# A change to a kernel

A Trainium2 kernel in raw Bass. Each change is traced through the code before it is run; then its result is given, and at the end why.

## The inputs

From the reference program:

~~~python
kernel_name = 'mk_seq_postln_d2_jaxref_r8_61a16f'
~~~

The reference program's inputs, by name, type and shape:

~~~text
L0_attn_hidden_states: float32 [4, 1024, 128]
L0_attn_Wq: float32 [128, 128]
L0_attn_Wk: float32 [128, 128]
L0_attn_Wv: float32 [128, 128]
L0_attn_conv_q: float32 [128, 4]
L0_attn_conv_k: float32 [128, 4]
L0_attn_conv_v: float32 [128, 4]
L0_attn_Wb: float32 [4, 128]
L0_attn_Wmix: float32 [4, 128]
L0_attn_norm_w: float32 [32]
L0_attn_Wo: float32 [128, 128]
L0_ffn_router_w: float32 [8, 128]
L0_ffn_w1: float32 [8, 256, 128]
L0_ffn_w2: float32 [8, 128, 256]
L1_attn_a_param: float32 [128]
L1_attn_w_in: float32 [8, 16, 16]
L1_attn_w_a: float32 [8, 16, 16]
L1_ffn_w1_w: float32 [512, 128]
L1_ffn_w1_s: float32 [512]
L1_ffn_w2_w: float32 [512, 128]
L1_ffn_w2_s: float32 [512]
L1_ffn_h1_w: float32 [512, 512]
L1_ffn_h1_s: float32 [512]
L1_ffn_h2_w: float32 [512, 512]
L1_ffn_h2_s: float32 [512]
L1_ffn_w3_w: float32 [128, 512]
L1_ffn_w3_s: float32 [128]
~~~

## The kernel

This version passes the check below. Parts that the changes do not touch are left out, as marked.

~~~python
from contextlib import ExitStack
import numpy as np
import concourse.bass as bass
import concourse.mybir as mybir
from concourse.alu_op_type import AluOpType as ALU
F32 = mybir.dt.float32
F32R = mybir.dt.float32r
U32 = mybir.dt.uint32
ACT = mybir.ActivationFunctionType
AX = mybir.AxisListType
B, L, D = 4, 1024, 128
NH, DK, C = 4, 32, 32
TOK = 128
NT = L // TOK
W = B * TOK
CN = TOK // C
CT = B * CN
NC = NT * CT
# ... lines 19 to 22 left out
FF = 512
FC = FF // 128
LN_EPS, RMS_EPS, L2_EPS = 1e-5, 1e-5, 1e-6
WF = 2 * FF + 2 * FC * FF + FC * 128
# ... lines 27 to 35 stand in the diff
N_CONST = C_SEL + E
V_S1, V_S2, V_HS1, V_HS2, V_S3, V_NORM, V_AP = 0, 4, 8, 12, 16, 17, 18
V_EPS, V_L2E, N_VEC = 19, 20, 21
def build(nc, io):
    ctx = ExitStack()
    with ctx:
        top = [(nc.sbuf_base + 63) // 64 * 64]
# ... lines 43 to 47 left out
        def over(name, shape, dt, at):
            return nc.alloc_sbuf_tensor_at(name, shape, dt, offset=at)
        def sb(name, shape, dt=F32):
            at = top[0]
            top[0] += cols(shape)
            return over(name, shape, dt, at)
# ... lines 54 to 84 left out
        temps = top[0]
        m1, m2, m3, m4 = (sb(n, [128, W]) for n in ("m1", "m2", "m3", "m4"))
        at_f = top[0]
        f1, f2, f3 = (sb(n, [128, W]) for n in ("f1", "f2", "f3"))
# ... lines 89 to 94 stand in the diff
        spread = sb("spread", [128, 8, NH, C])
# ... lines 96 to 125 stand in the diff
        btran = [oT[:, :], yg[:, 1, :]]
        kspread = [[spread[:, :, :, :], texp[:, :, :, :, :].rearrange("p s b h c -> p (s b) h c")],
                   [gb[:, :, :].rearrange("p s (g h c) -> p (s g) h c", h=NH, c=C),
# ... lines 129 to 139 stand in the diff
            beta_proj qkv_proj qkv_act sq_done ss_done rs_ln rs_act kq_done kt_done vt_done kexp_done gram_done
# ... lines 141 to 149 left out
        S = {n: sem(n) for n in names}
# ... lines 151 to 162 left out
        V, A, P, G = nc.vector, nc.scalar, nc.tensor, nc.gpsimd
        def rep(ap, axis, n):
            shape = list(ap.shape)
            shape[axis] = n
            return ap.broadcast_to(shape)
        def heads(n):
            return rep(cst[:, C_HEAD:C_HEAD + 128].rearrange("p (o h c) -> p o h c", o=1, h=NH), 1, n)
        def f32(ap):
            return ap.bitcast(F32)
# ... lines 172 to 174 left out
        def by_chunk(ap):
            return ap.rearrange("p (c i) -> p c i", c=CT)
        def need(eng, name, n):
            if n > 0:
                eng.wait_ge(S[name], n)
        def slot(t):
            return 1 if t % 2 == 0 or t >= LEAD else 0
        def x_slot(t):
            return 1 if t % 2 == 0 and t < LEAD else 0
        def last_in(which, t):
# ... lines 185 to 198 stand in the diff
            tails(NT - 3, NT - 2, NT - 1, NT - 4)
            dense(NT - 1, None, NT - 3)
# ... lines 201 to 206 left out
        def _(sp):
            def load_x(t):
                sp.dma_start(xt[:, :, :], io["xh"][:, bass.ds(t * B, B), :]).then_inc(S["x_in"], 16)
            def load_tb(t):
                sp.dma_start(tb[:, :, :, :].rearrange("p b n c -> p (b n) c"),
                             io["tt"][:, bass.ds(t * CT, CT), :]).then_inc(S["tb_in"], 16)
# ... lines 213 to 218 left out
            def store_out(t):
                sp.wait_ge(*after("x4", t + 1))
                sp.dma_start(io["out"][:, bass.ds(t * W, W)], f1[:, :]).then_inc(S["out_stored"], 16)
            def load_xs(t):
                need(sp, "beta_proj", t)
# ... lines 224 to 243 stand in the diff
            sp.dma_start(wsm[:, :, :], io["wsm"]).then_inc(S["w_in"], 16)
            sp.dma_start(vec[:, :], io["vec"]).then_inc(S["w_in"], 16)
# ... lines 246 to 284 stand in the diff
                    if s1 + 1 < NT:
                        for p in PIECES[s1 + 1]:
                            load_piece(p)
                    else:
                        store_tt(2)
                if l is not None:
                    store_out(l)
            schedule(sp, dense, tails)
            sp.wait_ge(*after("out_stored", 16 * NT))
        @block.tensor
        def _(pe):
# ... lines 296 to 301 left out
            def flat(ap):
                return ap.rearrange("p h c -> p (h c)")
            def beta(t):
                pe.wait_ge(S["xs_in"], 16 * t + 16)
                if t < LEAD:
                    need(pe, "bt_ready", t)
                    bk = 3
                else:
# ... lines 310 to 312 left out
                    bk = 7
# ... lines 314 to 337 left out
            def gram(t, g):
                pe.wait_ge(S["kq_done"], 2 * t + 2)
                pe.wait_ge(S["kexp_done"], 2 * t + g + 1)
                need(pe, "gram_read", 2 * (t - 1) + g + 1)
                if t >= LEAD:
# ... lines 343 to 349 stand in the diff
            beta(0)
# ... lines 351 to 367 left out
            def mean_product(n, t, src, bk):
                pe.wait_ge(S["y" + n], t + 1)
                mm(bank[bk][:, :], mean_w, src[:, :]).then_inc(S["mu" + n], 1)
            def var_product(n, t, src, bk):
                pe.wait_ge(S["sq" + n], t + 1)
# ... lines 373 to 379 stand in the diff
                           flat(pk[:, b * CN + n, SKT:SVT + 1, :]))
# ... lines 381 to 412 left out
            def down(t, e):
                pe.wait_ge(*after("lo0", E * t + e + 1))
                pe.wait_ge(*after("yg_ready", E * t + e))
                for c in range(HC):
                    if c == 1:
                        pe.wait_ge(*after("lo1", E * t + e + 1))
                    o, s = O_DN + (e * HC + c) * 128, (e % 2) * HC + c
# ... lines 420 to 426 stand in the diff
                if isinstance(m, int) and m in (0, 1):
                    pe.wait_ge(S["ws_lo"], WM // PIECE)
                    pe.wait_ge(S["rs_ln"], 2 * (LEAD + 2 + m))
# ... lines 430 to 476 left out
            def hidden(f, o, base, xh, xl, ready, done, chunks=range(FC)):
                for c, p in [(c, p) for c in chunks for p in (o, o + 1)]:
# ... lines 479 to 483 left out
                    i = mm3(bank[4 + p][:, :], wfh[:, w:w + 128], wfl[:, w:w + 128], xh[:, c, :], xl[:, c, :],
# ... lines 485 to 491 stand in the diff
                if f is not None:
                    last = f + 2 if m is not None else NT
# ... lines 494 to 573 left out
        def _(act):
# ... lines 575 to 578 left out
            def heads_in(t, m):
                s, p = slot(t), last_in(slot, t)
                act.wait_ge(S["qkv_proj"], 3 * t + m + 1)
                bk = bank[m if t < LEAD else 4 + m]
# ... lines 583 to 585 left out
                if m < 2:
                    need(act, "kq_done", 2 * p + 2)
                    need(act, "gram_done", 2 * p + 2)
                    A.activation(kq[s][m], bk[:, :], ACT.Silu).then_inc(S["qkv_act"], 1)
# ... lines 590 to 597 stand in the diff
                if t == NT - 1:
                    act.wait_ge(*after("d2", 1))
                A.activation(btanh[slot(t)], bank[3 if t < LEAD else 7][:, :], ACT.Tanh, scale=0.5).then_inc(S["bt_ready"], 1)
            def norms(t):
                s = slot(t)
                A.preload_act_table_set(LN_EXP)
                for m in range(2):
                    act.wait_ge(S["ss_done"], 2 * t + m + 1)
                    A.activation(squ[s][m], bank[4 + m][:, :], ACT.Ln, bias=l2e).then_inc(S["rs_ln"], 1)
                for m in range(2):
                    act.wait_ge(S["rs_ln"], 2 * t + m + 1)
# ... lines 609 to 618 stand in the diff
                    heads_in(t, m)
# ... lines 620 to 628 left out
            def rstd_ln(n, t, bk, dst):
                act.wait_ge(S["var" + n], t + 1)
                A.activation(dst[:, :], bank[bk][:, :], ACT.Ln, bias=eps).then_inc(S["rs" + n], 1)
# ... lines 632 to 638 stand in the diff
                            heads_in(s1, e)
                        if e == 3:
                            beta_in(s1)
                            norms(s1)
                            high_parts(s1)
                    if m is not None:
                        k = E * m + e
                        s = (e % 2) * HC
                        act.wait_ge(S["up_done"], HC * k + 1)
                        act.wait_ge(*after("lo0", k))
                        if e == 0 and f is not None:
                            act.wait_ge(S["f2_ready"], FC * f + 3)
# ... lines 651 to 657 stand in the diff
                        if e == 0 and f is not None:
                            act.wait_ge(S["f2_ready"], FC * f + 4)
                        A.activation(hf[:, 1, :], bank[5][:, :], ACT.Gelu).then_inc(S["gelu_done"], 1)
                        act.wait_ge(S["gbp_done"], k + 1)
                        act.wait_ge(*after("yg_ready", E * m + max(e - 1, 0)))
                        A.activation(gb[:, e % 2, :], bank[7][:, :], ACT.Copy).then_inc(S["gb_ready"], 1)
                    if a is not None and e == 5:
                        act.wait_ge(S["mixl_done"], a + 1)
                        act.wait_ge(*after("x1", a))
                        A.activation(a4[:, :], bank[3][:, :], ACT.Tanh, scale=0.5).then_inc(S["mix_act"], 1)
                    if f is not None and e == 3:
                        square("4", f, f1, f2)
# ... lines 670 to 684 left out
            def gelu2(f, o):
                if o < 2:
# ... lines 687 to 693 stand in the diff
                    silu(f, 0)
# ... lines 695 to 748 left out
                if A_:
                    rstd_ln("1", a, 2, a4)
                    rstd_exp("1", a, a4)
                if s1 is not None:
                    norms(s1)
                    high_parts(s1)
                if F_:
                    gelu1(f, 2)
                    gelu1(f, 3)
# ... lines 758 to 762 left out
                if A_:
                    act.wait_ge(S["tk3"], a + 1)
                    A.activation(gw[:, :, 0], gw[:, :, 1], ACT.Tanh, scale=0.5).then_inc(S["th_done"], 1)
                if M_:
                    A.preload_act_table_set(LN_EXP)
                    rstd_ln("3", m, 1, m3)
                    rstd_exp("3", m, m3)
                if F_:
                    gelu2(f, 2)
                    gelu2(f, 3)
            schedule(act, dense, tails)
        @block.gpsimd
        def _(pool):
# ... lines 776 to 778 left out
            def key_spread(t, g):
# ... lines 780 to 835 stand in the diff
                        s = (e % 2) * HC + 1
                        G.tensor_tensor(fbl[:, s, :], hf[:, 1, :], f32(fbh[:, s, :]), ALU.subtract)\
                            .then_inc(S["lo1"], 1)
                        if e:
                            pool.wait_ge(*after("yg_ready", k))
                            if e == 1:
                                pool.wait_ge(*after("d2", m))
                            else:
                                pool.wait_ge(*after("acc_ready", (E - 1) * m + e - 1))
                            G.tensor_tensor(acc[:, :], (x1 if e == 1 else acc)[:, :], yg[:, (e - 1) % 2, :], ALU.add)\
                                .then_inc(S["acc_ready"], 1)
                    if a is not None and e in (1, 3):
                        t_spread(a, e // 2 + 2)
                    if s1 is not None:
                        if e == 3:
# ... lines 851 to 859 stand in the diff
                        G.tensor_tensor(fal[:, c, :], hf[:, c % 2, :], f32(fah[:, c, :]), ALU.subtract)\
                            .then_inc(S["fa_ready"], 1)
                    for o in range(FC):
                        pool.wait_ge(S["h1_hi"], FC * f + o + 1)
# ... lines 864 to 875 stand in the diff
                if f is not None:
                    for o in range(FC):
# ... lines 878 to 885 stand in the diff
            tt, ts, stt = V.tensor_tensor, V.tensor_scalar, V.scalar_tensor_tensor
# ... lines 887 to 891 left out
            def split_x(t):
# ... lines 893 to 895 left out
                V.tensor_copy(xsh[x][:, :, :], xs[:, :, :]).then_inc(S["xt_hi"], 1)
                dve.wait_ge(S["xt_hi"], t + 1)
# ... lines 898 to 912 stand in the diff
                s = slot(t)
                dve.wait_ge(S["bt_ready"], t + 1)
                V.transpose(btran[s], btanh[s]).then_inc(S["beta_tmp"], 1)
                dve.wait_ge(S["beta_tmp"], t + 1)
# ... lines 917 to 923 stand in the diff
                c0 = t % 2 * CT + g * 8
                tt(pack[:, g * 8:(g + 1) * 8, SATT, :], bk[:, :, 1, :],
                   rep(causal.rearrange("p (o i) -> p o i", o=1), 1, 8), ALU.mult)
                tt(kkp[:, c0:c0 + 8, :], bk[:, :, 0, :],
                   rep(beta_tok[:, t * CT + g * 8:t * CT + g * 8 + 8].rearrange("p (c o) -> p c o", o=1), 2, C),
# ... lines 929 to 954 stand in the diff
                    .then_inc(S["t_ready"], 1)
            def centre_rows(w, total, name, count):
# ... lines 957 to 959 left out
                dve.wait_ge(S[name + "_mean"], count)
                tt(w, w, rep(total.rearrange("p (g o) -> p g o", o=1), 2, D), ALU.add).then_inc(S[name + "_cen"], 1)
# ... lines 962 to 969 stand in the diff
                            dve.wait_ge(S["w3_scaled"], 1)
                        i = CENTRED.index(p)
                        centre_rows(w, wsum[:, 4 * i:4 * i + 4], "ws", i + 1)
# ... lines 973 to 1005 left out
            V.tensor_copy(s3row[:, :], bank[6][:, 0:D]).then_inc(S["s3_read"], 1)
# ... lines 1007 to 1031 stand in the diff
            def scale(n, t, buf, rs, out):
# ... lines 1033 to 1040 left out
            def delta_qp(t, n):
                k = CN * t + n
                dve.wait_ge(S["m4_done"], k + 1)
                bk = bank[1][:, 0:256].rearrange("p (b s c) -> p b s c", b=B, s=2)
# ... lines 1045 to 1056 left out
            def gated(m, e):
                k = E * m + e
                dve.wait_ge(*after("dn_done", k + 1))
# ... lines 1060 to 1076 stand in the diff
                            centre_pieces(s1)
# ... lines 1078 to 1085 stand in the diff
                        dve.wait_ge(*after("gelu_done", 3 * k + 2))
# ... lines 1087 to 1091 left out
                        (delta_out if e % 2 else delta_qp)(a, e // 2)
# ... lines 1093 to 1098 stand in the diff
                        if not isinstance(x, int) or 0 <= x < NT:
# ... lines 1100 to 1108 left out
                    if a is not None and e % 2 and e < E - 1:
# ... lines 1110 to 1118 stand in the diff
                    tt(by_chunk(a3[:, :]), by_chunk(oT[:, :]), vT, ALU.subtract).then_inc(S["mix_o"], 1)
# ... lines 1120 to 1124 left out
                if m is not None:
                    gated(m, E - 1)
# ... lines 1127 to 1140 stand in the diff
                    stt(hf[:, c % 2, :], bank[5 + 2 * (c % 2)][:, :], vec[:, V_S2 + c:V_S2 + c + 1],
                        gb[:, c % 2, :], ALU.mult, ALU.mult).then_inc(S["glu_f"], 1)
# ... lines 1143 to 1159 left out
                if A_:
# ... lines 1161 to 1168 stand in the diff
                    scale("4", l, f1, f3, f1).then_inc(S["x4"], 1)
                hi1(0)
                hi1(1)
                if M_:
# ... lines 1173 to 1186 left out
                    V.tensor_copy(hst[:, :], m2[:, TOK - 1:W:TOK]).then_inc(S["hst_ready"], 1)
                    tt(m1[:, :], m2[:, :], x2[:, :], ALU.add).then_inc(S["y3"], 1)
                if s1 is not None:
# ... lines 1190 to 1196 stand in the diff
                    dve.wait_ge(S["x1_hi"], 2 * a + 1)
                    V.tensor_copy(x1h[:, :], x1[:, :]).then_inc(S["x1_hi"], 1)
# ... lines 1199 to 1233 left out
                if A_:
# ... lines 1235 to 1244 left out
                    tt(gate[:, :, :], gt2[:, :, 0, :], gt2[:, :, 1, :], ALU.add).then_inc(S["gate_ready"], 1)
                hi2(2)
# ... lines 1247 to 1255 stand in the diff
                    dve.wait_ge(S["gt_hi"], a + 1)
                    tt(gtT[32:32 + E, :], bank[3][0:E, :], f32(gtT[0:E, :]), ALU.subtract).then_inc(S["gt_ready"], 1)
            schedule(dve, dense, tails)
def _layout(a):
    f = lambda n: np.asarray(a[n], dtype=np.float32)
    T = lambda m: np.ascontiguousarray(m.T)
# ... lines 1262 to 1267 left out
    rep = lambda m: np.repeat(m, DK, axis=0).T
# ... lines 1269 to 1304 left out
def program(nc, ins):
    io = {n: nc.dram_tensor(f"in_{n}", v.shape, F32, kind="ExternalInput").ap() for n, v in ins.items()}
    io["out"] = nc.dram_tensor("out_0", (128, NT * W), F32, kind="ExternalOutput").ap()
    io["pack"] = nc.dram_tensor("pack", (128, NC, NPACK - 1, C), F32, kind="Internal").ap()
    io["tt"] = nc.dram_tensor("tt", (128, NC, C), F32, kind="Internal").ap()
# ... lines 1310 to 1319 left out
~~~

## The check

Each version is built for the chip and then run in the instruction-level simulator with its race detector on. The run must end, and the outputs must be finite and agree with the reference within bounds. A version can fail by a data race, a semaphore race, a deadlock, NaN or inf, wrong values, a read of memory that it has not written, or a refusal by the build. The simulator fills memory that was never written with NaN and refuses most reads of bytes that still belong to an earlier tile.

## Change 1, to the kernel above

~~~diff
--- before.py
+++ after.py
@@ -27,9 +27,9 @@
 WM = 2 * E * HID
 PIECE = 512
 NPIECE = (WM + WF) // PIECE
-PIECES = ((0, 1), (2, 3), (4, 5), (6, 7), (8, 9, 10), (11, 12, 13), (14, 15, 16), (17, 18))
+PIECES = ((0, 1, 2), (3, 4, 5), (6, 7), (8, 9), (10, 11, 12), (13, 14), (15, 16), (17, 18))
+PIECE_BUF = tuple(p % 2 if p < 13 else 0 for p in range(NPIECE))
 LEAD = 5
-KD = 8
 SK, SQ, SV, SATT, SKT, SVT = range(6)
 NPACK = 6
 C_ID, C_MEAN, C_HEAD, C_CAUSAL, C_EYE, C_SEL = 0, 128, 256, 384, 416, 448
@@ -89,6 +89,7 @@
         pk = sb("pk", [128, CT, NPACK, C])
         xt = sb("xt", [128, B, TOK + HALO])
         xv = xt[:, :, HALO:HALO + TOK]
+        at_xth = top[0]
         xth = sb("xth", [128, B, TOK + HALO], F32R); xtl = sb("xtl", [128, B, TOK + HALO], F32R)
         tb = sb("tb", [128, B, CN, C])
         texp = sb("texp", [128, 2, B, NH, C])
@@ -96,30 +97,33 @@
         sexp = sb("sexp", [128, B, NH, DK])
         qpc = sb("qpc", [128, B, 2, C])
         ws = [sb("ws0", [128, PIECE])]
+        tmp = sb("tmp", [128, 256])
         xs = sb("xs", [128, B, TOK + HALO])
         at_fa = top[0]
         fah = sb("fah", [128, FC, W], F32R); fal = sb("fal", [128, FC, W], F32R)
         at_fb = top[0]
         fbh = sb("fbh", [128, FC, W], F32R); fbl = sb("fbl", [128, FC, W], F32R)
         wmh = sb("wmh", [128, WM], F32R); wml = sb("wml", [128, WM], F32R)
-        wfh = sb("wfh", [128, WF], F32R); wfl = sb("wfl", [128, WF], F32R)
+        wfh = sb("wfh", [128, WF], F32R);
+        at_wfl = top[0]
+        wfl = sb("wfl", [128, WF], F32R)
         assert top[0] <= nc.sbuf_usable_end, top[0]
         wqkv = over("wqkv", [128, 3, 128], F32, temps)
         conv = over("conv", [128, 3, TAPS, 128], F32, temps + 2048)
         wtap = over("wtap", [128, 3, TAPS, 128], F32, at_x)
         wtaph = over("wtaph", [128, 3, TAPS, 128], F32R, at_f)
         wtapl = over("wtapl", [128, 3, TAPS, 128], F32R, at_x3)
+        i1 = at_wfl + 4 * 2560
         kkp = over("kkp", [128, 2 * CT, C], F32, at_fa)
-        apm = over("apm", [128, C, C], F32, at_fa + 4096)
-        ttp = over("ttp", [128, 2 * CT, C], F32, at_fa + 4096)
-        tpm = over("tpm", [128, C, C], F32, at_fa + 8192)
-        tmpv = over("tmpv", [128, 192], F32, at_fa + 12288)
-        tmpg = over("tmpg", [128, 160], F32, at_fa + 12288 + 768)
-        ws.append(over("ws1", [128, PIECE], F32, at_fa + 12288 + 768 + 640))
+        apms = [over("apm", [128, C, C], F32, at_fa + 4096), over("apm3", [128, C, C], F32, at_f)]
+        tpms = [over("tpm", [128, C, C], F32, at_fa + 8192), over("tpm3", [128, C, C], F32, at_xth)]
+        ttps = [over("ttp", [128, 2 * CT, C], F32, at_fa + 12288), over("ttp3", [128, 2 * CT, C], F32, at_f)]
+        ws.append(over("ws1", [128, PIECE], F32, temps + 6144))
         bank = [ps(f"bank{i}") for i in range(8)]
         xsh = [xth, over("xth1", [128, B, TOK + HALO], F32R, temps)]
         xsl = [xtl, over("xtl1", [128, B, TOK + HALO], F32R, temps + 2112)]
-        pks = [pk, over("pk1", [128, CT, NPACK, C], F32, at_fb)]
+        pk1, pk2 = (over(n, [128, CT, NPACK, C], F32, at) for n, at in (("pk1", i1), ("pk2", at_fb)))
+        pks = [pk, pk1, pk2, pk1] + [pk2] * 4
         kq = [[a1[:, :], a2[:, :]], [over(n, [128, W], F32, at_fb + 12288 + 2048 * i)[:, :] for i, n in enumerate(("k1", "q1"))]]
         squ = [[a3[:, :], a4[:, :]], [hf[:, 0, :], hf[:, 1, :]]]
         btanh = [a5[:, :], yg[:, 0, :]]
@@ -129,11 +133,17 @@
                     over("spread1", [128, 8, NH, C], F32, at_fb + 12288)[:, :, :, :]]]
         O_G, O_U, O_H1, O_H2, O_W3 = 0, FF, 2 * FF, 2 * FF + FC * FF, 2 * FF + 2 * FC * FF
         O_UP, O_DN = 0, E * HID
-        CENTRED = tuple(p for p in range(NPIECE) if O_DN <= p * PIECE < WM or p * PIECE >= WM + O_W3)
+        def col_of(p):
+            return (O_DN + p * PIECE) % WM
+        def buf_of(p):
+            return ws[PIECE_BUF[p]]
+        def loaded(p):
+            return S[f"ws_in{PIECE_BUF[p]}"], 16 * (PIECE_BUF[:p].count(PIECE_BUF[p]) + 1)
+        CENTRED = tuple(p for p in range(NPIECE) if p * PIECE < WM - O_DN or p * PIECE >= WM + O_W3)
         def high_of(p):
-            return wmh[:, p * PIECE:(p + 1) * PIECE] if p * PIECE < WM else wfh[:, p * PIECE - WM:(p + 1) * PIECE - WM]
+            return wmh[:, col_of(p):col_of(p) + PIECE] if p * PIECE < WM else wfh[:, p * PIECE - WM:(p + 1) * PIECE - WM]
         def low_of(p):
-            return wml[:, p * PIECE:(p + 1) * PIECE] if p * PIECE < WM else wfl[:, p * PIECE - WM:(p + 1) * PIECE - WM]
+            return wml[:, col_of(p):col_of(p) + PIECE] if p * PIECE < WM else wfl[:, p * PIECE - WM:(p + 1) * PIECE - WM]
         names = """w_in cst_in conv_in x_in pk_stored pk_loaded tb_in fw_in ws_in0 ws_in1 ws_hi ws_lo xs_in tt_stored
             ws_sum ws_mean ws_cen s3_row s3_read cen_ready w3_scaled wo_sum wo_mean wo_cen
             wtap_f wtap_hi wtap_done xt_hi xt_ready
@@ -185,14 +195,16 @@
             return max([p for p in range(t) if which(p) == which(t)], default=-1)
         def steps(half):
             return range(0, 16) if half == 0 else range(16, C - 1)
+        def pack_slot(t):
+            return 0 if t == 0 else 1 if t in (1, 3) else 2
         def schedule(eng, dense, tails):
             dense(None, 0, None, LEAD)
             tails(None, None, 0, None, LEAD + 1)
             dense(0, 1, None)
             tails(None, 0, 1, None, LEAD + 2)
-            dense(1, 2, None, None, True)
-            tails(0, 1, 2, None)
-            dense(2, 3, 0)
+            dense(1, 2, None, None, 1)
+            tails(0, 1, 2, None, None, 2)
+            dense(2, 3, 0, None, 3)
             with eng.Fori(2, NT - 2) as t:
                 tails(t - 1, t, t + 1, t - 2)
                 dense(t + 1, t + 2, t - 1)
@@ -224,20 +236,22 @@
                 need(sp, "xt_ready", t)
                 sp.dma_start(xs[:, :, :], io["xh"][:, t * B:(t + 1) * B, :]).then_inc(S["xs_in"], 16)
             def load_piece(p):
-                need(sp, "ws_lo", p - 1)
-                src = io["wm"][:, p * PIECE:(p + 1) * PIECE] if p < WM // PIECE else \
+                need(sp, "ws_lo", max([q + 1 for q in range(p) if PIECE_BUF[q] == PIECE_BUF[p]], default=0))
+                if p == 1:
+                    sp.wait_ge(S["wtap_f"], 1)
+                src = io["wm"][:, col_of(p):col_of(p) + PIECE] if p * PIECE < WM else \
                     io["wf"][:, p * PIECE - WM:(p + 1) * PIECE - WM]
-                sp.dma_start(ws[p % 2][:, :], src).then_inc(S[f"ws_in{p % 2}"], 16)
+                sp.dma_start(buf_of(p)[:, :], src).then_inc(S[f"ws_in{PIECE_BUF[p]}"], 16)
             def store_pack(t):
                 need(sp, "gram_read", 2 * t + 2)
                 need(sp, "kt_done", t + 1)
                 need(sp, "vt_done", t + 1)
-                need(sp, "pk_stored", 16 * t)
-                sp.dma_start(io["pack"][:, t * CT:(t + 1) * CT, :, :], pks[slot(t)][:, :, 1:, :]).then_inc(S["pk_stored"], 16)
+                need(sp, "pk_stored", 16 * (t - 1))
+                sp.dma_start(io["pack"][:, t * CT:(t + 1) * CT, :, :], pks[t][:, :, 1:, :]).then_inc(S["pk_stored"], 16)
             def store_tt(p):
                 need(sp, "t_ready", p + 1)
                 need(sp, "tt_stored", 16 * p)
-                sp.dma_start(io["tt"][:, 2 * p * CT:2 * (p + 1) * CT, :], ttp[:, :, :]).then_inc(S["tt_stored"], 16)
+                sp.dma_start(io["tt"][:, 2 * p * CT:2 * (p + 1) * CT, :], ttps[p // 3][:, :, :]).then_inc(S["tt_stored"], 16)
             sp.dma_start(wqkv[:, :, :], io["wqkv"]).then_inc(S["conv_in"], 16)
             sp.dma_start(conv[:, :, :, :], io["conv"]).then_inc(S["conv_in"], 16)
             load_xs(0)
@@ -246,39 +260,37 @@
             sp.dma_start(cst[:, :], io["cst"]).then_inc(S["cst_in"], 16)
             sp.dma_start(wr[:, :], io["wr"]).then_inc(S["fw_in"], 16)
             sp.dma_start(iota[:, :], io["iota"]).then_inc(S["fw_in"], 16)
-            load_piece(0)
-            load_piece(1)
+            for p in PIECES[0]:
+                load_piece(p)
             load_x(0)
             load_xs(1)
             for t in range(LEAD - 1):
                 load_xs(t + 2)
-                store_pack(t)
+                if t:
+                    store_pack(t)
                 for p in PIECES[t + 1]:
                     load_piece(p)
-            sp.wait_ge(S["pk_stored"], 16 * (LEAD - 1))
-            sp.dma_start(pk[:, :, 1:, :], io["pack"][:, 0:CT, :, :]).then_inc(S["pk_loaded"], 16)
             store_tt(0)
-            sp.wait_ge(S["tt_stored"], 16)
-            load_tb(0)
             store_pack(LEAD - 1)
             for p in PIECES[LEAD]:
                 load_piece(p)
-            def dense(m, a, f, s1=None, inv=False):
+            def dense(m, a, f, s1=None, inv=0):
                 if s1 is not None:
                     load_xs(s1 + 1)
                     store_tt(1)
                     store_pack(s1)
                     for p in PIECES[s1 + 1]:
                         load_piece(p)
-                if inv:
+                if inv == 3:
                     store_tt(3)
                     sp.wait_ge(S["tt_stored"], 64)
-            def tails(f, m, a, l, s1=None):
+            def tails(f, m, a, l, s1=None, inv=0):
                 if s1 is not None and s1 + 1 < NT:
                     load_xs(s1 + 1)
                 if a is not None and (not isinstance(a, int) or a < NT - 1):
                     if isinstance(a, int) and a in (0, 1):
-                        sp.wait_ge(S["tt_stored"], 32)
+                        sp.wait_ge(S["tt_stored"], 16 * (a + 1))
+                        sp.wait_ge(S["pk_stored"], 16 * (a + 1))
                     load_tile(a + 1)
                 if s1 is not None:
                     store_pack(s1)
@@ -343,7 +355,7 @@
                     pe.wait_ge(*((S["bt_ready"], t + 1) if g else (S["qkv_act"], 3 * t + 3)))
                 for c in range(8):
                     i = mm(bank[6 + g][:, c * 64:(c + 1) * 64], flat(kspread[slot(t)][g][:, c, :, :]),
-                           flat(pks[slot(t)][:, g * 8 + c, SK:SQ + 1, :]))
+                           flat(pks[t][:, g * 8 + c, SK:SQ + 1, :]))
                 i.then_inc(S["gram_done"], 1)
             pe.wait_ge(S["w_in"], 32)
             pe.wait_ge(S["wtap_done"], 1)
@@ -373,7 +385,7 @@
                 mm(bank[bk][:, :], mean_w, src[:, :]).then_inc(S["var" + n], 1)
             def delta_wu(t, n):
                 pe.wait_ge(S["texp_ready"], CN * t + n + 1)
-                pe.wait_ge(S["pk_loaded"], 16 * t + 16)
+                pe.wait_ge(S["pk_loaded"], 16 * t)
                 pe.wait_ge(*after("wu_ready", CN * t + n))
                 for b in range(B):
                     i = mm(bank[0][:, b * 64:(b + 1) * 64], flat(texp[:, n % 2, b, :, :]),
@@ -420,7 +432,7 @@
                     i = mm3(bank[6][:, :], wmh[:, o:o + 128], wml[:, o:o + 128], fbh[:, s, :], fbl[:, s, :],
                             start=c == 0, stop=c == HC - 1)
                 i.then_inc(S["dn_done"], 1)
-            def dense(m, a, f, s1=None, inv=False):
+            def dense(m, a, f, s1=None, inv=0):
                 if a is not None:
                     pe.wait_ge(*after("lg_ready", a))
                     delta_wu(a, 0)
@@ -485,7 +497,7 @@
                             start=c == 0, stop=c == FC - 1)
                     if c == FC - 1:
                         i.then_inc(S[done], 1)
-            def tails(f, m, a, l, s1=None):
+            def tails(f, m, a, l, s1=None, inv=0):
                 if s1 is not None:
                     beta(s1)
                     project(s1, 0)
@@ -590,8 +602,8 @@
                     act.wait_ge(S["qkv_act"], 3 * t + m + 1)
                     A.activation(squ[s][m], kq[s][m], ACT.Square).then_inc(S["sq_done"], 1)
                 else:
-                    need(act, "pk_stored", 16 * (p + 1))
-                    A.activation(pks[s][:, :, SV, :], by_chunk(bk[:, :]), ACT.Silu).then_inc(S["qkv_act"], 1)
+                    need(act, "pk_stored", 16 * last_in(pack_slot, t))
+                    A.activation(pks[t][:, :, SV, :], by_chunk(bk[:, :]), ACT.Silu).then_inc(S["qkv_act"], 1)
             def beta_in(t):
                 act.wait_ge(S["beta_proj"], t + 1)
                 need(act, "beta_tmp", last_in(slot, t) + 1)
@@ -609,10 +621,10 @@
                     A.activation(squ[s][m], squ[s][m], ACT.Exp, scale=-0.5).then_inc(S["rs_act"], 1)
             def high_parts(t):
                 for p in PIECES[t]:
-                    act.wait_ge(S[f"ws_in{p % 2}"], 16 * (p // 2) + 16)
+                    act.wait_ge(*loaded(p))
                     if p in CENTRED:
                         act.wait_ge(S["ws_cen"], CENTRED.index(p) + 1)
-                    A.activation(high_of(p), ws[p % 2][:, :], ACT.Copy).then_inc(S["ws_hi"], 1)
+                    A.activation(high_of(p), buf_of(p)[:, :], ACT.Copy).then_inc(S["ws_hi"], 1)
             act.wait_ge(S["w_in"], 32)
             for t in range(LEAD):
                 for m in range(3):
@@ -632,7 +644,7 @@
             def rstd_exp(n, t, dst):
                 act.wait_ge(*after("rs" + n, 2 * t + 1) if n in "34" else (S["rs" + n], 2 * t + 1))
                 A.activation(dst[:, :], dst[:, :], ACT.Exp, scale=-0.5).then_inc(S["rs" + n], 1)
-            def dense(m, a, f, s1=None, inv=False):
+            def dense(m, a, f, s1=None, inv=0):
                 for e in range(E):
                     if s1 is not None:
                         if e < 3:
@@ -651,7 +663,7 @@
                         A.activation(hf[:, 0, :], bank[4][:, :], ACT.Gelu).then_inc(S["gelu_done"], 1)
                         act.wait_ge(*after("dn_done", E * m + max(e - 1, 0)))
                         if e == 0 and isinstance(m, int) and m in (0, 1):
-                            act.wait_ge(S["pk_stored"], 16 * (LEAD + 2 + m))
+                            act.wait_ge(S["pk_stored"], 16 * (LEAD + 1 + m))
                         A.activation(fbh[:, s, :], bank[4][:, :], ACT.Gelu).then_inc(S["gelu_done"], 1)
                         act.wait_ge(S["up_done"], HC * k + 2)
                         act.wait_ge(*after("lo1", k))
@@ -687,7 +699,7 @@
                     gelu(f, o, "h2_done", "h2_act", V_HS2, "fb_ready", FC * f + 3 + o)
                 else:
                     gelu(f, o, "h2_done", "h2_act", V_HS2, "f2_ready", FC * f + o - 1)
-            def tails(f, m, a, l, s1=None):
+            def tails(f, m, a, l, s1=None, inv=0):
                 F_, M_, A_, L_ = f is not None, m is not None, a is not None, l is not None
                 if F_:
                     act.wait_ge(*after("yg_ready", E * (f + 2 if M_ else NT)))
@@ -780,56 +792,59 @@
                 s, p = slot(t), last_in(slot, t)
                 pool.wait_ge(S["kq_done"], 2 * t + 1 + g)
                 need(pool, "gram_done", 2 * p + g + 1)
-                G.tensor_tensor(kspread[s][g], rep(pks[s][:, g * 8:(g + 1) * 8, SK:SK + 1, :], 2, NH), heads(8),
+                G.tensor_tensor(kspread[s][g], rep(pks[t][:, g * 8:(g + 1) * 8, SK:SK + 1, :], 2, NH), heads(8),
                                 ALU.mult).then_inc(S["kexp_done"], 1)
             def low_parts(t):
                 for p in PIECES[t]:
                     pool.wait_ge(S["ws_hi"], p + 1)
-                    G.tensor_tensor(low_of(p), ws[p % 2][:, :], f32(high_of(p)), ALU.subtract).then_inc(S["ws_lo"], 1)
-            def solve_init(p):
-                need(pool, "t_turned", p)
-                need(pool, "tg_step", (C - 1 - KD) * p)
-                G.memset(tpm[:, :, :], 0.0).then_inc(S["tinit"], 1)
-                pool.wait_ge(S["tinit"], 2 * p + 1)
-                G.memset(tpm[:, :, :].rearrange("p i k -> p (i k)")[:, 0:C * C:C + 1], 1.0).then_inc(S["tinit"], 1)
+                    G.tensor_tensor(low_of(p), buf_of(p)[:, :], f32(high_of(p)), ALU.subtract).then_inc(S["ws_lo"], 1)
             def solve(p, rows):
+                apm, tpm = apms[p // 3], tpms[p // 3]
                 for j in rows:
-                    if j < KD:
-                        continue
-                    n, k, done = C - 1 - j, j + 1 - KD, (C - 1 - KD) * p + j - KD
-                    if j == KD:
+                    n, k, done = C - 1 - j, j + 1, (C - 1) * (p - 1) + j
+                    if j == 0:
                         pool.wait_ge(S["inv_in"], p + 1)
+                        pool.wait_ge(S["t_turned"], p)
+                        G.memset(tpm[:, :, :], 0.0).then_inc(S["tinit"], 1)
+                        pool.wait_ge(S["tinit"], 2 * p + 1)
+                        G.memset(tpm[:, :, :].rearrange("p i k -> p (i k)")[:, 0:C * C:C + 1], 1.0).then_inc(S["tinit"], 1)
                         pool.wait_ge(S["tinit"], 2 * p + 2)
                     need(pool, "tg_step", done)
-                    m = tmpg[:, 0:n * k].rearrange("p (i k) -> p i k", i=n)
+                    m = tmp[:, 0:n * k].rearrange("p (i k) -> p i k", i=n)
                     a = rep(apm[:, j, j + 1:C].rearrange("p (i o) -> p i o", o=1), 2, k)
-                    r = rep(tpm[:, j:j + 1, KD:j + 1], 1, n)
+                    r = rep(tpm[:, j:j + 1, 0:k], 1, n)
                     G.tensor_tensor(m, a, r, ALU.mult).then_inc(S["tg_mul"], 1)
                     pool.wait_ge(S["tg_mul"], done + 1)
-                    o = tpm[:, j + 1:C, KD:j + 1]
+                    o = tpm[:, j + 1:C, 0:k]
                     G.tensor_tensor(o, o, m, ALU.subtract).then_inc(S["tg_step"], 1)
-            solve_init(0)
+            tpm = tpms[0]
+            G.memset(tpm[:, :, :], 0.0).then_inc(S["tinit"], 1)
+            pool.wait_ge(S["tinit"], 1)
+            G.memset(tpm[:, :, :].rearrange("p i k -> p (i k)")[:, 0:C * C:C + 1], 1.0).then_inc(S["tinit"], 1)
             for t in range(LEAD):
                 key_spread(t, 0)
                 key_spread(t, 1)
                 low_parts(t)
-                if t >= 2:
-                    solve(t // 2 - 1, steps(t % 2))
-                if t == 3:
-                    solve_init(1)
             def t_spread(a, n):
-                pool.wait_ge(S["tb_in"], 16 * a + 16)
                 if isinstance(a, int) and a == 0:
                     pool.wait_ge(S["gram_done"], 2 * LEAD - 2)
+                    pool.wait_ge(S["t_ready"], 1)
+                    src = ttps[0][:, 0:CT, :].rearrange("p (b n) c -> p b n c", b=B)
+                else:
+                    pool.wait_ge(S["tb_in"], 16 * a)
+                    src = tb
                 pool.wait_ge(*after("m2_done", CN * a + max(n - 1, 0)))
-                G.tensor_tensor(texp[:, n % 2, :, :, :], rep(tb[:, :, n:n + 1, :], 2, NH), heads(B), ALU.mult)\
+                G.tensor_tensor(texp[:, n % 2, :, :, :], rep(src[:, :, n:n + 1, :], 2, NH), heads(B), ALU.mult)\
                     .then_inc(S["texp_ready"], 1)
-            def dense(m, a, f, s1=None, inv=False):
+            def dense(m, a, f, s1=None, inv=0):
+                if s1 is not None:
+                    t_spread(0, 0)
+                    t_spread(0, 1)
                 for e in range(E):
-                    if s1 is not None and e in (0, 2):
-                        solve(s1 // 2 - 1, range(16, 23) if e == 0 else range(23, C - 1))
-                    if inv:
-                        solve(3, range(4 * e, min(4 * e + 4, C - 1)))
+                    if s1 is not None:
+                        solve(1, range(4 * e, min(4 * e + 4, C - 1)))
+                    if inv == 1:
+                        solve(3, range(2 * e, 2 * e + 2))
                     if m is not None:
                         k = E * m + e
                         pool.wait_ge(S["hi1"], k + 1)
@@ -851,9 +866,7 @@
                             key_spread(s1, 0)
                             key_spread(s1, 1)
                             low_parts(s1)
-                if s1 is not None:
-                    solve_init(s1 // 2)
-            def tails(f, m, a, l, s1=None):
+            def tails(f, m, a, l, s1=None, inv=0):
                 if f is not None:
                     for c in range(FC):
                         pool.wait_ge(S["glu_hi"], FC * f + c + 1)
@@ -864,12 +877,13 @@
                         G.tensor_tensor(fbl[:, o, :], hf[:, o % 2, :], f32(fbh[:, o, :]), ALU.subtract)\
                             .then_inc(S["fb_ready"], 1)
                 if s1 is not None:
-                    solve(2, steps(s1 % 2))
+                    solve(2, steps(s1 % 2)[:8])
                     key_spread(s1, 0)
                     key_spread(s1, 1)
                     low_parts(s1)
-                    if s1 == NT - 1:
-                        solve_init(3)
+                    solve(2, steps(s1 % 2)[8:])
+                if inv == 2:
+                    solve(3, range(16, C - 1))
                 if a is not None and (not isinstance(a, int) or a < NT - 1):
                     t_spread(a + 1, 0)
                     t_spread(a + 1, 1)
@@ -878,8 +892,6 @@
                         pool.wait_ge(S["h2_hi"], FC * f + o + 1)
                         G.tensor_tensor(fal[:, o, :], hf[:, o % 2, :], f32(fah[:, o, :]), ALU.subtract)\
                             .then_inc(S["f2_ready"], 1)
-            t_spread(0, 0)
-            t_spread(0, 1)
             schedule(pool, dense, tails)
         @block.vector
         def _(dve):
@@ -898,15 +910,15 @@
                 tt(xsl[x][:, :, :], xs[:, :, :], f32(xsh[x][:, :, :]), ALU.subtract).then_inc(S["xt_ready"], 1)
             def unit_rows(t):
                 s = slot(t)
-                pack = pks[s]
-                need(dve, "pk_stored", 16 * (last_in(slot, t) + 1))
+                pack = pks[t]
+                need(dve, "pk_stored", 16 * last_in(pack_slot, t))
                 for m in range(2):
                     dve.wait_ge(S["rs_act"], 2 * t + m + 1)
                     tt(pack[:, :, SK + m, :], by_chunk(kq[s][m]), by_chunk(squ[s][m]), ALU.mult).then_inc(S["kq_done"], 1)
                 dve.wait_ge(S["kq_done"], 2 * t + 1)
                 V.transpose(pack[:, :, SKT, :], pack[:, :, SK, :]).then_inc(S["kt_done"], 1)
             def value_rows(t):
-                pack = pks[slot(t)]
+                pack = pks[t]
                 dve.wait_ge(S["qkv_act"], 3 * t + 3)
                 V.transpose(pack[:, :, SVT, :], pack[:, :, SV, :]).then_inc(S["vt_done"], 1)
             def beta_rows(t):
@@ -917,7 +929,7 @@
                 ts(beta_tok[:, t * CT:(t + 1) * CT], btran[s][:, 0:W:C], 0.5, 0.5, ALU.mult, ALU.add)\
                     .then_inc(S["beta_tok_done"], 1)
             def gram_rows(t, g):
-                pack = pks[slot(t)]
+                pack = pks[t]
                 bk = bank[6 + g][:, :].rearrange("p (c s i) -> p c s i", c=8, s=2)
                 dve.wait_ge(S["gram_done"], 2 * t + g + 1)
                 dve.wait_ge(S["beta_tok_done"], t + 1)
@@ -929,26 +941,32 @@
                    ALU.mult).then_inc(S["gram_read"], 1)
             def solve_in(p):
                 dve.wait_ge(S["gram_read"], 4 * p + 4)
-                need(dve, "tt_stored", 16 * p)
-                V.transpose(apm[:, :, :], kkp[:, :, :].rearrange("p c j -> p j c")).then_inc(S["inv_in"], 1)
-            def solve(p, rows):
+                need(dve, "t_turned", p)
+                V.transpose(apms[p // 3][:, :, :], kkp[:, :, :].rearrange("p c j -> p j c")).then_inc(S["inv_in"], 1)
+            def solve(rows):
+                apm, tpm = apms[0], tpms[0]
                 for j in rows:
-                    n, k, done = C - 1 - j, min(j + 1, KD), (C - 1) * p + j
+                    n, k = C - 1 - j, j + 1
                     if j == 0:
-                        dve.wait_ge(S["inv_in"], p + 1)
-                        dve.wait_ge(S["tinit"], 2 * p + 2)
-                    need(dve, "tv_step", done)
-                    m = tmpv[:, 0:n * k].rearrange("p (i k) -> p i k", i=n)
+                        dve.wait_ge(S["inv_in"], 1)
+                        dve.wait_ge(S["tinit"], 2)
+                    need(dve, "tv_step", j)
+                    m = tmp[:, 0:n * k].rearrange("p (i k) -> p i k", i=n)
                     a = rep(apm[:, j, j + 1:C].rearrange("p (i o) -> p i o", o=1), 2, k)
                     r = rep(tpm[:, j:j + 1, 0:k], 1, n)
                     tt(m, a, r, ALU.mult).then_inc(S["tv_mul"], 1)
-                    dve.wait_ge(S["tv_mul"], done + 1)
+                    dve.wait_ge(S["tv_mul"], j + 1)
                     o = tpm[:, j + 1:C, 0:k]
                     tt(o, o, m, ALU.subtract).then_inc(S["tv_step"], 1)
             def solve_out(p):
-                dve.wait_ge(S["tv_step"], (C - 1) * (p + 1))
-                dve.wait_ge(S["tg_step"], (C - 1 - KD) * (p + 1))
-                V.transpose(ttp[:, :, :].rearrange("p c i -> p i c"), tpm[:, :, :]).then_inc(S["t_turned"], 1)
+                ttp = ttps[p // 3]
+                if p == 0:
+                    dve.wait_ge(S["tv_step"], C - 1)
+                else:
+                    dve.wait_ge(S["tg_step"], (C - 1) * p)
+                    need(dve, "tt_stored", 16 * p)
+                    dve.wait_ge(S["texp_ready"], CN)
+                V.transpose(ttp[:, :, :].rearrange("p c i -> p i c"), tpms[p // 3][:, :, :]).then_inc(S["t_turned"], 1)
                 dve.wait_ge(S["t_turned"], p + 1)
                 tt(ttp[:, :, :], ttp[:, :, :],
                    rep(beta_tok[:, 2 * p * CT:2 * (p + 1) * CT].rearrange("p (c o) -> p c o", o=1), 2, C), ALU.mult)\
@@ -962,8 +980,8 @@
             def centre_pieces(t):
                 for p in PIECES[t]:
                     if p in CENTRED:
-                        w = ws[p % 2][:, :].rearrange("p (g o) -> p g o", o=D)
-                        dve.wait_ge(S[f"ws_in{p % 2}"], 16 * (p // 2) + 16)
+                        w = buf_of(p)[:, :].rearrange("p (g o) -> p g o", o=D)
+                        dve.wait_ge(*loaded(p))
                         if p == NPIECE - 1:
                             tt(w, w, rep(s3row[:, :].rearrange("p (g o) -> p g o", g=1), 1, FC), ALU.mult)\
                                 .then_inc(S["w3_scaled"], 1)
@@ -1007,25 +1025,27 @@
             split_x(1)
             centre_rows(wsm[:, 2:3, :], wsum[:, 20:21], "wo", 1)
             for t in range(LEAD):
-                if t >= 2 and t % 2:
-                    solve(t // 2 - 1, steps(t % 2)[:8])
                 unit_rows(t)
                 value_rows(t)
                 beta_rows(t)
-                if t >= 2 and t % 2 == 0:
-                    solve_in(t // 2 - 1)
-                    solve(t // 2 - 1, steps(t % 2)[:8])
-                if t == 1:
+                centre_pieces(t)
+                if t == 0:
                     softplus_log()
-                centre_pieces(t)
-                if t >= 2:
-                    solve(t // 2 - 1, steps(t % 2)[8:])
-                if t == 3:
-                    solve_out(0)
                 if t + 2 <= LEAD:
                     split_x(t + 2)
+                if t == 2:
+                    solve(range(12))
+                if t == 3:
+                    solve(range(20, C - 1))
+                    solve_out(0)
                 gram_rows(t, 0)
                 gram_rows(t, 1)
+                if t == 1:
+                    solve_in(0)
+                if t == 2:
+                    solve(range(12, 20))
+                if t == 3:
+                    solve_in(1)
             def centre(n, t, buf, bk):
                 dve.wait_ge(S["mu" + n], t + 1)
                 tt(buf[:, :], buf[:, :], bank[bk][:, :], ALU.subtract).then_inc(S["d" + n], 1)
@@ -1060,17 +1080,12 @@
                 dve.wait_ge(*after("gb_ready", k + 1))
                 dve.wait_ge(*after("acc_ready", (E - 1) * m + max(e - 1, 0)))
                 tt(yg[:, e % 2, :], bank[6][:, :], gb[:, e % 2, :], ALU.mult).then_inc(S["yg_ready"], 1)
-            def dense(m, a, f, s1=None, inv=False):
-                if inv:
-                    solve_in(3)
+            def dense(m, a, f, s1=None, inv=0):
                 if a is not None:
                     delta_spread(a, 0)
                 for e in range(E):
                     if s1 is not None:
-                        if e < 4:
-                            solve(s1 // 2 - 1, steps(1)[4 * e:4 * e + 4])
                         if e == 4:
-                            solve_out(s1 // 2 - 1)
                             unit_rows(s1)
                             value_rows(s1)
                             beta_rows(s1)
@@ -1078,8 +1093,6 @@
                             split_x(s1 + 1)
                         if e == 6:
                             gram_rows(s1, 0)
-                    if inv:
-                        solve(3, range(4 * e, min(4 * e + 4, C - 1)))
                     if m is not None:
                         k = E * m + e
                         s = (e % 2) * HC
@@ -1093,6 +1106,8 @@
                     if e == 0 and f is not None:
                         dve.wait_ge(*after("w3_done", f + 1))
                         dve.wait_ge(*after("out_stored", 16 * f))
+                        if inv == 3:
+                            dve.wait_ge(S["tt_stored"], 64)
                         tt(f1[:, :], bank[6][:, :], x3[:, :], ALU.add).then_inc(S["d4"], 1)
                     if e == 0:
                         x = m - 1 if m is not None else f + 1 if f is not None else NT
@@ -1110,9 +1125,8 @@
                         delta_spread(a, e // 2 + 1)
                 if s1 is not None:
                     gram_rows(s1, 1)
-                    solve_in(s1 // 2)
-                if inv:
-                    solve_out(3)
+                    solve_out(1)
+                    solve_in(2)
                 if a is not None:
                     vT = pk[:, :, SV, :]
                     dve.wait_ge(*after("o_copied", CN * a + CN))
@@ -1127,14 +1141,14 @@
                     dve.wait_ge(*after("acc_ready", (E - 1) * (m + 1)))
                     dve.wait_ge(*after("yg_ready", E * (m + 1)))
                     tt(m1[:, :], acc[:, :], yg[:, (E - 1) % 2, :], ALU.add).then_inc(S["d2"], 1)
-            def tails(f, m, a, l, s1=None):
+            def tails(f, m, a, l, s1=None, inv=0):
                 F_, M_, A_, L_ = f is not None, m is not None, a is not None, l is not None
                 def glu(c):
                     k = FC * f + c
                     dve.wait_ge(*after("g_act", k + 1))
                     dve.wait_ge(S["u_done"], k + 1)
                     if c == 0 and isinstance(f, int) and f == 0:
-                        dve.wait_ge(S["tt_stored"], 64)
+                        dve.wait_ge(S["tt_stored"], 48)
                     if c == 0:
                         dve.wait_ge(*after("lo1", E * (f + 2 if M_ else NT)))
                     dve.wait_ge(*after("fa_ready", FC * f + max(c - 1, 0)))
@@ -1161,8 +1175,6 @@
                     dve.wait_ge(S["ors_done"], 2 * a + 2)
                     stt(a3[:, :], a1[:, :], vec[:, V_NORM:V_NORM + 1], a5[:, :], ALU.mult, ALU.mult)\
                         .then_inc(S["og_done"], 1)
-                if s1 is not None:
-                    solve(2, steps(s1 % 2)[0:5])
                 if M_:
                     scale("2", m, m1, m3, x2).then_inc(S["x2"], 1)
                 if L_:
@@ -1190,7 +1202,6 @@
                     value_rows(s1)
                     beta_rows(s1)
                     centre_pieces(s1)
-                    solve(2, steps(s1 % 2)[5:8])
                 if A_:
                     dve.wait_ge(*after("gelu_done", 3 * E * a))
                     scale("1", a, bank[3], a4, x1).then_inc(S["x1_hi"], 1)
@@ -1247,9 +1258,11 @@
                 hi2(3)
                 if s1 is not None:
                     gram_rows(s1, 1)
-                    solve(2, steps(s1 % 2)[8:])
                     if s1 == NT - 1:
                         solve_out(2)
+                        solve_in(3)
+                if inv == 2:
+                    solve_out(3)
                 if A_:
                     dve.wait_ge(S["gtp_done"], a + 1)
                     V.tensor_copy(gtT[0:E, :], bank[3][0:E, :]).then_inc(S["gt_hi"], 1)
~~~

### Trace

1. Diff in order.
 - PIECES regrouped, with PIECES[0] now (0,1,2); PIECE_BUF added (buffers 0/1 up to piece 12, then 0); KD removed.
 - at_xth and at_wfl offsets, new `tmp` [128,256]; apms/tpms/ttps pairs; ws1 moved to temps+6144; pk1 at i1, pk2 at at_fb, pks indexed by tile.
 - col_of, buf_of, loaded; CENTRED, high_of and low_of rebased.
 - schedule: `inv` becomes 1, 2 or 3.
 - SP: load_piece waits changed, store_pack, store_tt, start-up order by PIECES[0], pack reload dropped, load waits in tails.
 - PE: pks[t], pk_loaded count. ACT: pk_stored counts, loaded(p).
 - Pool: the whole solve for groups 1, 2 and 3, texp source ttps[0] for tile 0. DVE: solve of group 0 only, solve_in/solve_out moved, tt_stored waits.

2. Piece arithmetic. WF = 1024 + 4096 + 512 = 5632 columns. With E=8, HID=256 (consistent with the loops over 31 rows by 4 and with 19 pieces), WM = 4096 and NPIECE = 19. col_of(0) = 2048, col_of(3) = 3584, col_of(4) = 0, col_of(7) = 1536. CENTRED: p*512 < 2048 gives 0..3, and p*512 >= 9216 gives 18. That is five pieces, as before, so wsum columns 0..19 are unchanged and the wo column 20 is free. Every column of wmh/wml is still written once. Closes.

3. Buffer 1. ws1 at temps+6144 is m4, 2048 bytes. `conv` starts at temps+2048 and spans 3*4*128*4 = 6144 bytes with TAPS=4, so it ends at temps+8192 and contains ws1. Is piece 1 loaded over conv before it is consumed? `if p == 1: sp.wait_ge(S["wtap_f"], 1)` stands before that DMA; the increment of wtap_f is in lines left out. xth1/xtl1 end near temps+4208, short of 6144. The last piece in buffer 1 is 11, in PIECES[4], ahead of the main phases. No fault visible.

4. New waits of load_piece, by hand. p=0: empty list, 0, no wait. p=1: PIECE_BUF[0]=0 differs from 1, so 0, only wtap_f. p=2: PIECE_BUF[0] = 0 = PIECE_BUF[2], so `need(sp, "ws_lo", 1)` is a real wait. p=3: q=1, wait 2. In the middle, p=12: q=10, wait 11. At p=14: q=13, wait 14. Last, p=18: q=17, wait 18. The counts are right for reuse of each buffer. The new point is where p=2 stands.

5. SP start-up order after the change: wqkv, conv, load_xs(0), wsm, vec, cst, wr, iota, then `for p in PIECES[0]: load_piece(p)`, giving 0, 1, 2, then `load_x(0)`, then `load_xs(1)`. Previously the two pieces 0 and 1 asked for ws_lo -1 and 0, so nothing stopped SP before load_xs(1). Now SP stands at ws_lo >= 1 with only tile 0 of xs issued. Who raises ws_lo to 1, and does it need tile 1?

6. ws_lo is raised in Pool's `low_parts(t)`: `.then_inc(S["ws_lo"], 1)`. Pool's loop for t=0 is `key_spread(0, 0)`, `key_spread(0, 1)`, `low_parts(0)`. key_spread(0,0) has `pool.wait_ge(S["kq_done"], 2 * t + 1 + g)`, that is kq_done >= 1, and the second asks for 2. So low_parts(0) is behind kq_done = 2. The two tpm memsets ahead of the loop add only a wait on tinit and are harmless.

7. kq_done is raised by DVE in `unit_rows(t)`: `tt(pack[:, :, SK + m, :], ...).then_inc(S["kq_done"], 1)`. The DVE program reads `split_x(1)`, then `centre_rows(wsm[:, 2:3, :], wsum[:, 20:21], "wo", 1)`, then `for t in range(LEAD): unit_rows(t)`. The waits of one engine block are taken in its program order, so unit_rows(0) is behind split_x(1).

8. Does split_x(1) need load_xs(1)? It copies `xs[:, :, :]` into xsh. There is one `xs` buffer; load_xs(1) carries `need(sp, "xt_ready", t)` and `need(sp, "beta_proj", t)`, so tile 1 replaces tile 0 only after split_x(0) raised xt_ready. The arrival wait of split_x lies in lines 893 to 895, which are left out. PE's beta shows the count, `pe.wait_ge(S["xs_in"], 16 * t + 16)`. The passing version could only be free of a race between the xs DMA and this copy if split_x(1) waits for xs_in >= 32, itself or through another engine's wait. The Trainium skill's DMA page says only the full increment means that the data landed, so such a wait stays unmet until the second xs DMA is issued.

9. The ring: SP at load_piece(2) needs ws_lo 1; Pool at key_spread(0,0) needs kq_done 1; DVE at split_x(1) needs xs_in 32; SP issues that DMA only after load_piece(2). Could ACT or PE break it? ACT raises ws_hi, which Pool reads after key_spread, and PE projects tile 0 and raises qkv_proj; neither engine raises kq_done, which DVE raises only behind split_x(1). Could another load of xs exist earlier? `load_xs(t + 2)` in the LEAD loop is later still. Nothing breaks the ring.

10. Does a second reason reinforce it? Piece 0 is centred now, so ACT's high_parts(0) waits `ws_cen` >= 1, raised by DVE's centre_pieces(0), also after split_x(1). Even without key_spread, Pool's `pool.wait_ge(S["ws_hi"], 1)` would hang on the same DVE position. The ring closes by two paths.

11. Remaining places, briefly. pk1 at at_wfl+10240, 16*6*32*4 = 12288 bytes, ends at 22528 = 5632*4, exactly the end of wfl. tmp holds up to 16*16 = 256 elements (j=15: n=16, k=16), fitting 256. DVE rows of group 0 end before solve_out(0); Pool's group 1 then uses tmp after inv_in 2 and t_turned 1. solve_out(1) waits texp_ready >= CN = 4, with t_spread(0,2) and (0,3) raised in Pool's dense at e=1,3 only if a is not None; dense(None, 0, None, LEAD) has a=0, so this is met. All of these come later than the ring.

12. Weighing: the start-up ring is met on every schedule, before any later reuse of memory. A race needs code that is never reached. The unseen line that the ring rests on is the xs_in wait in split_x, called for because split_x(1) copies what load_xs(1) brings. The expected end is that SP, Pool and DVE wait on one another for ever during tile 0.

Verdict before the run: it deadlocks (chance of passing: 3 in 100).

### Result

The version deadlocked.

~~~text
DeadlockException: Deadlock detected!
simulate(): machine quiescent with 28 timeline(s) still parked — deadlock:
  core 0 I-148: parked on SemWait { wait: SyncWait { sync_type: semaphore, id: 111, ant_name: Some("ws_lo"), wait_mode: sem_ge_imm, wait_value: Some(1), wait_reg: None }, receive_overhead_ns: 0 }
  core 0 I-3422: parked on SemWait { wait: SyncWait { sync_type: semaphore, id: 116, ant_name: Some("ws_cen"), wait_mode: sem_ge_imm, wait_value: Some(1), wait_reg: None }, receive_overhead_ns: 8 }
  core 0 I-370: parked on SemWait { wait: SyncWait { sync_type: semaphore, id: 112, ant_name: Some("xs_in"), wait_mode: sem_ge_imm, wait_value: Some(32), wait_reg: None }, receive_overhead_ns: 12 }
  core 0 I-4679: parked on SemWait { wait: SyncWait { sync_type: semaphore, id: 136, ant_name: Some("kq_done"), wait_mode: sem_ge_imm, wait_value: Some(1), wait_reg: None }, receive_overhead_ns: 35 }
[cut]
~~~

## Trying a fix

Step 9 found this ring: `ws_lo` 1 is SP at `load_piece(2)`, `xs_in` 32 is DVE at `split_x(1)`, and `kq_done` 1 is Pool at `key_spread(0, 0)`. `ws_cen` 1 is step 10's ACT wait. The repair tried here issues `load_xs(1)` ahead of piece 2.

~~~diff
--- before.py
+++ after.py
@@ -261,8 +261,10 @@
             sp.dma_start(wr[:, :], io["wr"]).then_inc(S["fw_in"], 16)
             sp.dma_start(iota[:, :], io["iota"]).then_inc(S["fw_in"], 16)
-            for p in PIECES[0]:
+            for p in PIECES[0][:2]:
                 load_piece(p)
             load_x(0)
             load_xs(1)
+            for p in PIECES[0][2:]:
+                load_piece(p)
             for t in range(LEAD - 1):
                 load_xs(t + 2)
~~~

DVE now gets `xs_in` 32 and reaches `unit_rows(0)` and `centre_pieces(0)`. Piece 0 can then raise `ws_lo` to 1, which releases piece 2 before `load_xs(2)` is needed. Pieces keep their order and counts. The remaining risk is a fault that the ring hid: `softplus_log()` moved to tile 0, the one `wtap_f` count that guards buffer 1, or a race among the new overlays, whose left-out neighbours cannot be traced. Chance of passing: 66 in 100.

The patched version deadlocked.

~~~text
DeadlockException: Deadlock detected!
simulate(): machine quiescent with 9 timeline(s) still parked — deadlock:
  Core 0: DVE waits for SP, SP waits for PL, PL waits for DVE.
  The program has branches, so an instruction said to be still to come may never run.
  Core 0: DVE is stuck at I-6256 (TensorTensor, kernel.py:988): ws_in0 (Sem108) is 192 and must be >= 208. SP I-243 (DMACopy, kernel.py:244) would add 16, but SP is stuck at it.
  Core 0: SP is stuck at I-243 (DMACopy, kernel.py:244): ws_lo (Sem111) is 17 and must be >= 18. PL I-5053 (TensorTensor, kernel.py:802) would add 1, but comes 4 instructions after I-5047, where PL is stuck; 1 more instruction would add to it.
[cut]
~~~

### A second try, on top of the first

The start-up ring is gone, and another one that it hid now shows. Buffer 0 takes 13 pieces, 0, 2, 4, 6, 8, 10 and 12 to 18, so `ws_in0` 208 is DVE in `centre_pieces(7)` wanting piece 18. SP needs `ws_lo` 18, the low part of piece 17, before loading it. Pool is a few instructions short of that in tile 7, likely at `key_spread(7, 0)`, whose `kq_done` likely comes from a `unit_rows(7)` in left-out DVE lines after `centre_pieces(7)`. The `PIECES` group (17, 18) now shares one buffer, by the new `PIECE_BUF`, where two buffers served before. The repair tried here finishes piece 17 before tile 7. Grouping it with 15 and 16, none of them centred, does that; buffer 1 holds `m4` by then.

~~~diff
--- before.py
+++ after.py
@@ -28,5 +28,5 @@
 PIECE = 512
 NPIECE = (WM + WF) // PIECE
-PIECES = ((0, 1, 2), (3, 4, 5), (6, 7), (8, 9), (10, 11, 12), (13, 14), (15, 16), (17, 18))
+PIECES = ((0, 1, 2), (3, 4, 5), (6, 7), (8, 9), (10, 11, 12), (13, 14), (15, 16, 17), (18,))
 PIECE_BUF = tuple(p % 2 if p < 13 else 0 for p in range(NPIECE))
 LEAD = 5
~~~

`low_parts(6)` now raises `ws_lo` to 18, so SP can load piece 18 without Pool entering tile 7. SP waits for 17 at piece 17 in its dense part, but `high_parts(6)` and `low_parts(6)` handle 15, 16 and 17 back to back, and `ws_lo` 17 was already reached. Order, buffers and `CENTRED` stay. Later phases have not run yet: the overlays of `f1`, `xth` and `wfl` and the third and fourth solves may still hide a race. Chance of passing: 70 in 100.

The patched version passed the check.

The pass bears out both moves together. The first was run alone, and it removed the start-up ring and showed the second one; the second was not run alone, and the patched version was not run on a chip. They cure both rings, keeping the new overlays and solves, and give up only the place of piece 2's load ahead of `load_xs(1)` and the grouping of piece 17 with piece 18. The first try's `xs_in` 32 "is DVE at `split_x(1)`" is false: I-370 lies between SP and ACT numbers, DVE's near I-6256, so it is likely PE's `beta(1)`. The place of `unit_rows(7)` was a guess at left-out lines.

## Why change 1 failed

Each engine takes its waits in program order, so a load may wait only for work that depends neither on that load nor on a later DMA of its own queue; the code and the messages give this rule. Before the change, pieces alternated between two buffers under `need(sp, "ws_lo", p - 1)`. Pieces 0 and 1 therefore waited for nothing ahead of `load_xs(1)`.

The second fault has the same form at the other end. A group handled within one tile may not need a buffer twice if the second load feeds DVE work on which Pool's release of the first depends. Before the change piece 18 asked for the low part of piece 16, finished in tile 6; with one buffer it asked for that of piece 17, a piece of the same tile.

A chip would hang too (not run): the Trainium skill's hang page names unsatisfiable semaphore waits as a cause.

The trace in hindsight. The forecast was right, with the real cause of the first deadlock. Step 5 decided it, steps 6 to 9 closed the ring, and step 10's second path appears as `ws_cen` 1. Step 8 inferred the wait inside `split_x`, because its lines are left out; the `xs_in` 32 entry is likely PE's and supports the count without naming DVE.

The trace missed the second ring. Step 4 worked out the wait of piece 18 and found it right for reuse of the buffer, but did not ask whether piece 17 could be finished in tile 7 before piece 18 arrived. The patched version passes with the `wtap_f` wait that step 3 left open, though its increment stays unseen.

To carry over. When a load list is regrouped or its staging buffers become fewer, work out each load's reuse wait, at the first piece and the last, and check that what raises it does not depend on a DMA the same queue issues later, that load included.
